# A change to a kernel

A Trainium2 kernel in raw Bass. Each change is traced through the code before it is run; then its result is given, and at the end why.

## The inputs

From the reference program:

~~~python
kernel_name = 'mk_vit_tower_d1_tok_img768_r4_1b4a77'
~~~

The reference program's inputs, by name, type and shape:

~~~text
x: float32 [32, 3, 96, 96]
L0_tok_W_repr: float32 [5, 3]
L0_tok_b_repr: float32 [5]
L0_tok_W_proj: float32 [5, 192, 256]
L0_tok_b_proj: float32 [5, 192]
L0_attn_W_qkv: float32 [2304, 192]
L0_attn_W_out: float32 [192, 768]
L0_ffn_gate_w: float32 [192, 8]
L0_ffn_gate_b: float32 [8]
L0_ffn_w1: float32 [8, 192, 768]
L0_ffn_b1: float32 [8, 768]
L0_ffn_w2: float32 [8, 768, 192]
L0_ffn_b2: float32 [8, 192]
~~~

## The kernel

This version passes the check below. Parts that the changes do not touch are left out, as marked.

~~~python
from contextlib import ExitStack
import numpy as np
import concourse.bass as bass
from concourse import mybir
ALU = mybir.AluOpType
ACT = mybir.ActivationFunctionType
AX = mybir.AxisListType
F32 = mybir.dt.float32
F32R = mybir.dt.float32r
FP16 = mybir.dt.float16
U32 = mybir.dt.uint32
I32 = mybir.dt.int32
IMAGES, CHANNELS, SIDE, PATCH = 32, 3, 96, 16
GRID = SIDE // PATCH
PER_IMAGE = GRID * GRID
TOKENS = IMAGES * PER_IMAGE
REPR, D = 5, 192
# ... lines 18 to 23 stand in the diff
TT = 128
NT = BT // TT
TILES = NB * NT
KX = CHANNELS * PATCH * PATCH // P
DA, DB = 128, 64
PAIRS = HEADS // 2
GROUP = 2
GT = GROUP * PER_IMAGE
NU = TOKENS // GT
HALF = 64
# ... lines 34 to 38 left out
SLOT = 128
FFT = (TOKENS + EXPERTS * (SLOT - 1)) // SLOT
MORE = FFT - EXPERTS
FCH = FF // P
UP = FF + FF // 2 + FCH
SPARE_ROW = TOKENS
FULL = TOKENS // SLOT
# ... lines 46 to 55 stand in the diff
W2_PIECES = [slice(0, 3), slice(3, 5), slice(5, 7), slice(7, EXPERTS)]
W1_FIRST = 6
HELD = 12 * PER_IMAGE
V_SLOTS, P_SLOTS, H_SLOTS, ROW_SLOTS = 6, 4, 7, 4
# ... lines 60 to 62 left out
UNITS = [range(b * BT // GT, (b + 1) * BT // GT) for b in range(NB)]
GROUPS = [[t for t in range(TILES) if last_unit(t) in units] for units in UNITS]
NG = max(len(group) for group in GROUPS)
KNOWN = GROUPS[-1][0]
LN = [(0, t) for t in range(NT)]
for b in range(NB):
    LN += [(0, t) for t in range(NT * (b + 1), NT * (b + 2)) if t < TILES] + [(1, t) for t in GROUPS[b]]
def queries(b):
    return [(w, c, b) for w, c in QK]
def values_of(b):
    return [("v", t, f) for t in range(NT * b, NT * (b + 1)) for f in range(2)]
def middle(b):
# ... lines 75 to 89 stand in the diff
def image_runs(t):
    found, tok = [], t * TT
    while tok < (t + 1) * TT:
        image, at = divmod(tok, PER_IMAGE)
        n = min(PER_IMAGE - at, (t + 1) * TT - tok)
        found.append((tok - t * TT, n, image // GROUP, image % GROUP * HALF + at))
# ... lines 96 to 100 left out
def half_of(image, k):
    at = HALF * ((image + k) % 2)
    return slice(at, at + PER_IMAGE)
def held(b):
    found, tok = [], b * BT
    while tok < (b + 1) * BT:
        n = min(HELD - tok % HELD, (b + 1) * BT - tok)
# ... lines 108 to 114 stand in the diff
            return ctx.enter_context(nc.sbuf_tensor(name, shape, dt))
        def sb_shared(*tensors):
            handles = []
            for i, (name, shape, dt) in enumerate(tensors):
                if i < len(tensors) - 1:
                    with nc.sbuf_tensor(name, shape, dt) as t:
                        handles.append(t)
                else:
                    handles.append(sb(name, shape, dt))
            return handles
        def sem(name):
            return ctx.enter_context(nc.semaphore(name))
        psum = ctx.enter_context(nc.psum_tensor("psum", [P, 8, 512], F32))
        wr_br = sb("wr_br", [P, REPR * CHANNELS + REPR])
        wr, br = wr_br[:, 0:REPR * CHANNELS], wr_br[:, REPR * CHANNELS:]
        bp = sb("bp", [REPR, D])
# ... lines 131 to 149 stand in the diff
                  w2s[0:SPAN, 7, :, :].rearrange("p c d -> p (c d)")[:, 0:p_cols]]
        b2s = sb("b2s", [P, EXPERTS, D])
        wp_scaled = w2s[:, :, :, :].rearrange("p e c d -> p (e c d)")[:, 0:4 * REPR * D].rearrange(
            "p (c h r e) -> p c h r e", c=2, h=2, r=REPR)
        ident = sb("ident", [P, P])
        ones = sb("ones", [P, TT])
        before = sb("before", [TT, TT], FP16)
# ... lines 157 to 173 left out
        kT = kTf[:, 0:PAIRS * HELD].rearrange("p (k n) -> p k n", k=PAIRS)
        probs = kTf[0:SPAN, PAIRS * HELD:].rearrange("p (s n) -> p s n", s=P_SLOTS)
        wp = late[:, 0:2 * REPR * D].rearrange("p (h r e) -> p h r e", h=2, r=REPR)
        oT = sb("oT", [P, PAIRS, BT])
        top = sb("top", [SPAN, 2, HEADS])
        total = sb("total", [SPAN, 2, HEADS])
# ... lines 180 to 190 stand in the diff
        level = sb("level", [TT, NG, EXPERTS])
        chosen = sb("chosen", [TT, NG])
        last_ids = sb("last_ids", [TT, NG, EXPERTS], FP16)
        onehots = sb("onehots", [TT, TILES, EXPERTS], FP16)
        place = sb("place", [TT, NG, EXPERTS])
        ranked = sb("ranked", [TT, (NG + 1) * EXPERTS])
# ... lines 197 to 231 left out
        wq_here = [sem(f"wq_here{i}") for i in range(WQ_PIECES)]
# ... lines 233 to 235 left out
        wo_here = sem("wo_here")
# ... lines 237 to 240 left out
        free = [sem(f"acc_free{i}") for i in ACC]
# ... lines 242 to 244 left out
        small_full, small_free = sem("small_full"), sem("small_free")
# ... lines 246 to 249 left out
        xn_ready = sem("xn_ready")
        xn_hi_ready = sem("xn_hi_ready")
        xnB_ready = sem("xnB_ready")
        rows_ready = sem("rows_ready")
# ... lines 254 to 260 stand in the diff
        ids_full, ids_ready = sem("ids_full"), sem("ids_ready")
        dve_step = sem("dve_step")
        pool_step = sem("pool_step")
# ... lines 264 to 267 left out
        scaled = sem("scaled")
# ... lines 269 to 276 left out
        def acc(bank):
            return psum[:, ACC[bank], :]
        def taken(eng, slot):
            bank, before_it = slot
            eng.wait_ge(free[bank], before_it + 1)
        def all_taken(eng, keys):
            last = {}
# ... lines 284 to 287 left out
        def complete(eng, slot):
            bank, before_it = slot
            eng.wait_ge(full[bank], before_it + 1)
        def block_of(t):
            return [t in group for group in GROUPS].index(True)
        def values_here(eng, u):
            eng.wait_ge(v_here[u % V_SLOTS], 16 * runs_to(u))
        def passed(name, eng):
            eng.sem_inc(waited[name], 1)
        block = ctx.enter_context(nc.Block())
        @block.sync
        def _(sp):
            sp.sem_inc(rows_sent, 16)
            sp.dma_start(wr_br[:, :], reps).then_inc(wp_here[0], 16)
            sp.dma_start(bp[:, :], b_proj).then_inc(br_here, 16)
            for i in range(2):
# ... lines 304 to 315 stand in the diff
            def load_x(b):
                for i in range(NT):
                    sp.wait_ge(xn_ready, NT * (b - 1) + i + 1)
                    sp.dma_start(xb[:, i, :, :], xT[NT * b + i]).then_inc(x_here, 16)
            load_x(1)
            sp.dma_start(w1s[:, 0:W1_FIRST, :], w1_b1[:, 0:W1_FIRST, :]).then_inc(w1_here, 16)
            sp.dma_start(b2s[:, :, :], b2.partition_broadcast(P)).then_inc(b2_here, 16)
            def place_values(b):
                if b > 0:
                    complete(sp, product("at", UNITS[b - 1][-1]))
                for t in range(NT * b, NT * (b + 1)):
                    sp.wait_ge(v_ready, t + 1)
                    for at, n, u, to in RUNS[t]:
                        sp.dma_start(v[to:to + n, u % V_SLOTS, :],
                                     v_tiles[at:at + n, t % NT, :]).then_inc(v_here[u % V_SLOTS], 16)
            def send_rows(b):
                t0, t1 = GROUPS[b][0], GROUPS[b][-1] + 1
                sp.wait_ge(rows_ready, t1 + 1)
                sp.dma_start(table[t0 * TT:t1 * TT, :].rearrange("(t p) d -> p t d", p=TT),
                             rows[:, 0:t1 - t0, :]).then_inc(rows_sent, 16)
            def load_w2(i, ready):
                e = W2_PIECES[i]
                sp.dma_start(w2s[:, e, :, :], w2[:, e, :, :]).then_inc(ready, 16)
# ... lines 339 to 341 left out
            sp.wait_ge(weff_ready[1], 1)
            load_w2(0, w2_here)
            place_values(1)
            sp.wait_ge(xn_ready, TILES)
            sp.dma_start(w1s[:, W1_FIRST:EXPERTS, :], w1_b1[:, W1_FIRST:EXPERTS, :]).then_inc(w1_here, 16)
# ... lines 347 to 353 left out
        def _(pe):
            def into(slot):
                bank, before_it = slot
                pe.wait_ge(free[bank], before_it)
                return acc(bank)
            def tokens(t):
                slot = product("tok", t)
                dst = into(slot)
                pe.wait_ge(x_here, 16 * NT * (t // NT + 1))
                for k in range(KX):
                    mm = pe.matmul(dst[0:TT, 0:D], xb[:, t % NT, k, :], weff[:, k // 2, k % 2, :],
                                   start=(k == 0), stop=(k == KX - 1))
                mm.then_inc(full[slot[0]], 1)
            def turn(slot, src, at, col):
                dst = into(slot)
                pe.transpose(dst[0:DA, 0:TT], src[:, at, col:col + DA], ident[0:TT, 0:TT])
                pe.transpose(dst[0:DB, TT:2 * TT], src[:, at, col + DA:col + D],
                             ident[0:TT, 0:TT]).then_inc(full[slot[0]], 1)
# ... lines 372 to 380 stand in the diff
                return mm
            def heads(which, c, b):
                slot = product(which, c, b)
                dst = into(slot)
                col = (0 if which == "q" else HD) + c * P
                cs = slice(col, col + P)
                split_product(dst[:, 0:BT], [
                    (wqA_hi[:, cs], xnA_hi), (wqA_hi[:, cs], xnA_lo), (wqA_lo[:, cs], xnA_hi),
                    (wqB[:, cs], xnB), (wqB[:, cs], xnB_lo2)]).then_inc(full[slot[0]], 1)
            def values(t, f):
# ... lines 391 to 398 stand in the diff
            def scores(u):
                pe.wait_ge(sc_free, u + 1)
                for c in range(PAIRS):
                    for i in range(GROUP):
                        t0 = (u * GT + i * PER_IMAGE) % HELD
                        for k in range(2):
                            heads_ = slice(DH * k, DH * (k + 1))
                            mm = pe.matmul(psum[half_of(i, k), SIDE_BANKS[k], c * PER_IMAGE:(c + 1) * PER_IMAGE],
                                           qT[heads_, c, t0:t0 + PER_IMAGE], kT[heads_, c, t0:t0 + PER_IMAGE],
                                           start=True, stop=True)
                mm.then_inc(sc_full, 1)
            def turn_probs(u):
# ... lines 411 to 413 left out
                if u == UNITS[b][0]:
                    pe.wait_ge(small_free, 2 * b + 1)
                for c in range(PAIRS):
                    to = slice(c * PER_IMAGE, (c + 1) * PER_IMAGE)
                    for k in range(2):
                        cols = slice((k * PAIRS + c) * PER_IMAGE, (k * PAIRS + c + 1) * PER_IMAGE)
                        for i in range(GROUP):
                            half = half_of(i, k)
                            mm = pe.matmul(psum[HALF * i:HALF * i + PER_IMAGE, TR_BANKS[k], to],
                                           probs[half, u % P_SLOTS, cols], ident[half, half], start=True, stop=True)
                mm.then_inc(tr_full, 1)
            def attend(u):
                slot = product("at", u)
                dst = into(slot)
                pe.wait_ge(tr_free, u + 2)
                values_here(pe, u)
                for c in range(PAIRS):
                    for k in range(2):
                        j = 2 * c + k
                        mm = pe.matmul(dst[DH * k:DH * (k + 1), c * GT:(c + 1) * GT],
                                       v[0:SPAN, u % V_SLOTS, j * DH:(j + 1) * DH],
                                       probsT[u % 2][:, j * GT:(j + 1) * GT],
                                       start=True, stop=True)
                mm.then_inc(full[slot[0]], 1)
            def project(t):
# ... lines 439 to 460 stand in the diff
                if b == NB - 1:
                    pe.matmul(psum[0:TT, SMALL_BANK, 0:n * EXPERTS], ident[0:TT, 0:TT],
                              filled[:, :].unsqueeze(1).to_broadcast([TT, n, EXPERTS]), start=True, stop=False)
                pe.wait_ge(onehot_ready, b + 1)
                dst, tiles = psum[0:TT, SMALL_BANK, :], [onehots[:, t, :] for t in GROUPS[b]]
                for t in range(n):
                    col = t * EXPERTS
# ... lines 468 to 470 left out
                    mm = pe.matmul(dst[:, col:col + EXPERTS], before[:, :], tiles[t], start=(t == 0 and b < NB - 1),
                                   stop=(b < NB - 1 or t == n - 1))
                if b == NB - 1:
                    mm.then_inc(small_full, 1)
                    dst = psum[0:TT, TOTALS_BANK, :]
                col = n * EXPERTS
                for t in range(n):
                    mm = pe.matmul(dst[:, col:col + EXPERTS], all1[:, :], tiles[t],
                                   start=(t == 0), stop=(t == n - 1))
                mm.then_inc(totals_full if b == NB - 1 else small_full, 1)
            def first_lists(t0, t1):
                for i in range(t0, t1):
                    known = i < KNOWN
                    mm = pe.matmul(psum[:, IDS_BANK, 0:EXPERTS],
# ... lines 485 to 487 left out
                if t1 == TILES:
                    mm.then_inc(ids_full, 1)
            def keep_clock(n, bank):
                for _ in range(n):
                    pe.transpose(psum[:, bank, 0:P], ident[:, :], ident[:, :])
# ... lines 493 to 495 left out
            dst = into(slot)
# ... lines 497 to 502 left out
            pe.matmul(dst[0:TT, 0:D], ones[0:REPR, :], bp[:, :], start=False, stop=True).then_inc(full[slot[0]], 1)
# ... lines 504 to 510 left out
            for c in (0, 2, 1):
                pe.wait_ge(weff_ready[c], 1)
                for t in range(NT):
                    slot = product("tok", t)
                    for i in range(2):
                        mm = pe.matmul(acc(slot[0])[0:TT, 0:D], xb[:, t, 2 * c + i, :],
# ... lines 517 to 526 stand in the diff
            all_taken(pe, [("xt", t) for t in range(NT)])
            for n, key in enumerate(QK):
                if n == QK_FIRST:
# ... lines 530 to 538 stand in the diff
                if b == 0:
                    pe.wait_ge(wq_hi_ready, 6)
                    pe.wait_ge(wq_split, 6)
# ... lines 542 to 555 left out
            def middle_block(b):
                u, n, rows_of = UNITS[b][0], NT * (b + 1), GROUPS[b]
                def products(c0, c1):
                    for key in queries(b + 1)[c0:c1]:
                        heads(*key)
# ... lines 561 to 573 left out
                project(rows_of[0])
                attend(u + 3)
                turn_tokens(n + 2)
                attend(u + 4)
# ... lines 578 to 596 stand in the diff
                all_taken(pe, queries(b))
                scores(u)
# ... lines 599 to 617 left out
                turn_probs(u + 4)
                attend(u + 3)
# ... lines 620 to 637 stand in the diff
                middle_block(b)
                values_and_scores(b + 1)
            middle_block(NB - 2)
            last_block(NB - 1)
            keep_clock(6, TR_BANK)
# ... lines 643 to 647 left out
            def more_lists():
                pe.wait_ge(in_tile_ready, 1)
                for i in range(TILES):
                    mm = pe.matmul(psum[:, MORE_BANK, 0:MORE], at_slot[:, i, :], in_tile[:, i, :],
                                   start=(i == 0), stop=(i == TILES - 1))
                mm.then_inc(ids_full, 1)
            def turn_x(j):
                dst = psum[:, FX_BANKS[j % 2], :]
# ... lines 656 to 658 left out
                pe.transpose(dst[0:DB, SLOT:2 * SLOT], xg[j % 4][:, D + DA:2 * D], ident[:, :]).then_inc(fxt_full, 1)
            def up(j, between=None):
# ... lines 661 to 664 left out
                for c in range(FCH):
                    at = c // 2 * P
# ... lines 667 to 671 left out
                for c in range(FCH):
                    at, half = c // 2 * P, slice(DB * (c % 2), DB * (c % 2 + 1))
                    mm = pe.matmul(psum[:, 2 * p2 + c % 2, at:at + SLOT], w[half, FF + at:FF + at + P],
                                   fxB[p2][half, :], start=False, stop=(c >= FCH - 2))
                mm.then_inc(up_full, 1)
            def down(j):
# ... lines 678 to 690 left out
                for c in range(FCH):
                    if c % 2 == 0:
                        pe.wait_ge(hid_ready, FCH // 2 * j + c // 2 + 1)
                    mm = pe.matmul(psum[:, Y_BANKS[j % 2], 0:D], hidT[j % 2][:, c * P:(c + 1) * P],
# ... lines 695 to 707 left out
        def _(act):
# ... lines 709 to 713 left out
            for c in (2, 1):
                for r in range(REPR):
                    s = r * CHANNELS + c
                    ins = act.activation(wp_scaled[:, c - 1, :, r, :], wp[:, :, r, :], ACT.Identity,
# ... lines 718 to 724 left out
            def round_wqA(i):
                act.wait_ge(wq_here[i], 32)
                act.copy(piece(wqA_hi, i), piece(wqA_in, i)).then_inc(wq_hi_ready, 1)
            def round_wqB(i):
                act.wait_ge(wq_here[i], 32)
                act.copy(piece(wqB[0:DB, :], i), piece(wqB_in[0:DB, :], i)).then_inc(wq_hi_ready, 1)
# ... lines 731 to 733 left out
            for t in range(NT):
# ... lines 735 to 737 left out
                act.copy(h[:, t, :], acc(slot[0])[0:TT, 0:D]).then_inc(free[slot[0]], 1)
            def take_xn_hi(t):
# ... lines 740 to 742 left out
                toks = slice(t % NT * TT, (t % NT + 1) * TT)
                act.copy(xnA_hi[:, toks], src[:, 0:TT])
                act.copy(xnB[0:DB, toks], src[0:DB, TT:2 * TT]).then_inc(xn_hi_ready, 1)
                act.wait_ge(xn_hi_ready, t + 1)
                act.copy(xnB[DB:2 * DB, toks], xnB[0:DB, toks]).then_inc(xnB_ready, 1)
            def take(w, c, b):
                slot = product(w, c, b)
                complete(act, slot)
                for to, tokens in held(b):
                    cp = act.copy((qT if w == "q" else kT)[:, c, to], acc(slot[0])[:, tokens])
                cp.then_inc(free[slot[0]], 1)
# ... lines 754 to 757 left out
            def take_v(t, f):
                slot = product("v", t, f)
                if f == 0 and t >= NT:
# ... lines 761 to 766 stand in the diff
                    act.sem_inc(v_ready, 1)
            def take_probs(u):
                act.wait_ge(tr_full, u + 1)
                for i in range(GROUP):
                    keys = slice(HALF * i, HALF * i + PER_IMAGE)
                    dst = probsT[u % 2][keys, :].rearrange("p (c k m n) -> p m k c n", c=PAIRS, k=2, m=GROUP)
                    cp = act.copy(dst[:, i, :, :, :],
                                  psum[keys, TR_BANKS[0]:TR_BANKS[1] + 1, 0:WIDTH // 2].rearrange(
                                      "p k (c n) -> p k c n", c=PAIRS))
                cp.then_inc(tr_free, 1)
            def take_attended(u):
                slot = product("at", u)
                complete(act, slot)
                src = acc(slot[0])[:, 0:WIDTH].rearrange("p (c n) -> p c n", c=PAIRS)
                at = u * GT % BT
                n = min(GT, BT - at)
                cp = act.copy(oT[:, :, at:at + n], src[:, :, 0:n])
# ... lines 784 to 795 stand in the diff
                take(*key, 0)
                if n == 3:
# ... lines 798 to 813 left out
            def middle_block(b):
                u, n, rows_of = UNITS[b][0], NT * (b + 1), GROUPS[b]
                def products(c0, c1):
                    for key in queries(b + 1)[c0:c1]:
                        take(*key)
# ... lines 819 to 823 left out
                        take_xn_hi(n + i)
                take_probs(u + 4)
# ... lines 826 to 839 stand in the diff
                exponentials(u)
                take_v(t, 1)
# ... lines 842 to 853 left out
                take_attended(u + 1)
                exponentials(u + 5)
# ... lines 856 to 865 stand in the diff
                        act.activation(rows[:, i0, D:2 * D], rows[:, i0, 0:D], ACT.Identity, bias=shift[:, :],
                                       scale=rstd[:, 1, i0:i0 + 1]).then_inc(rows_ready, 1)
                    act.wait_ge(rows_ready, r + i1 + 1)
                    act.dma_start(table[(r + i0) * TT:(r + i1) * TT, :].rearrange("(t p) d -> p t d", p=TT),
                                  rows[:, i0:i1, :]).then_inc(rows_sent, 16)
# ... lines 871 to 879 left out
            def take_w1(j):
# ... lines 881 to 885 left out
                act.copy(w1_of(j), w1s[:, bass.ds(e, 1), :].rearrange("p o f -> p (o f)")).then_inc(w1_ready, 1)
# ... lines 887 to 900 left out
        def _(dve):
            steps = [0]
            def own(ins):
                ins.then_inc(dve_step, 1)
                steps[0] += 1
                dve.wait_ge(dve_step, steps[0])
            def layernorm_stats(src, kind, t):
                own(dve.bn_stats(stats[:, kind, t, :], src))
                passed("dve", dve)
                dve.bn_aggr(mv[:, kind, t, :], stats[:, kind, t, :]).then_inc(ln_stats, 1)
            def layernorm(dst, src, kind, t):
                return dve.tensor_scalar(dst, src, mv[:, kind, t, 0:1], rstd[:, kind, t:t + 1],
                                         ALU.subtract, ALU.mult)
            def normed(kind, t):
                dve.wait_ge(ln_rstd, LN.index((kind, t)) + 1)
            def take_tokens(t):
                slot = product("tok", t)
                complete(dve, slot)
# ... lines 919 to 928 stand in the diff
                src = acc(slot[0])
                toks = slice(t % NT * TT, (t % NT + 1) * TT)
                dve.tensor_tensor(xnA_lo[:, toks], src[:, 0:TT], xnA_hi[:, toks], ALU.subtract)
                dve.tensor_tensor(xnB_lo[:, toks], src[0:DB, TT:2 * TT], xnB[0:DB, toks],
                                  ALU.subtract).then_inc(free[slot[0]], 1)
            def split_wqA(i):
                dve.wait_ge(wq_hi_ready, 2 * i + 1)
                dve.tensor_tensor(piece(wqA_lo, i), piece(wqA_in, i), piece(wqA_hi, i),
                                  ALU.subtract).then_inc(wq_split, 1)
            def split_wqB(i):
                dve.wait_ge(wq_hi_ready, 2 * i + 2)
                dve.tensor_tensor(piece(wqB[DB:2 * DB, :], i), piece(wqB_in[0:DB, :], i), piece(wqB[0:DB, :], i),
                                  ALU.subtract).then_inc(wq_split, 1)
            def over_sides(a):
                return a.rearrange("p (k c) -> p k c", k=2)
            def soften(u):
# ... lines 945 to 948 left out
                dve.tensor_tensor(probs[:, u % P_SLOTS, :].rearrange("p (k c n) -> p k c n", k=2, c=PAIRS), sc,
                                  most.unsqueeze(3).to_broadcast([SPAN, 2, PAIRS, PER_IMAGE]),
                                  ALU.subtract).then_inc(sc_free, 1)
            def normalise(u):
# ... lines 953 to 956 left out
                dve.tensor_tensor(ex, ex, share[:, u % 2, :].unsqueeze(2).to_broadcast([SPAN, HEADS, PER_IMAGE]),
                                  ALU.mult).then_inc(probs_ready, 1)
            dve.sem_inc(rows_ready, 1)
            dve.sem_inc(fx_ready, 1)
            dve.sem_inc(y_ready, 1)
            dve.memset(xnB_lo2[DB:2 * DB, :].bitcast(F32), 0.0)
            dve.memset(psum[:, SIDE_BANKS[0]:TR_BANKS[1] + 1, 0:WIDTH // 2], 0.0).then_inc(sc_free, 1)
            dve.wait_ge(wp_here[0], 32)
            dve.wait_ge(wp_here[1], 16)
            for r in range(REPR):
# ... lines 967 to 969 left out
                else:
                    ins = dve.scalar_tensor_tensor(weff[:, 0, :, :], wp[:, :, r, :], wr[:, s:s + 1],
# ... lines 972 to 976 left out
            for n, c in enumerate((2, 1)):
# ... lines 978 to 982 left out
                dve.tensor_tensor(weff[:, c, :, :], part[:, :, 0, :], part[:, :, 4, :], ALU.add).then_inc(weff_ready[c], 1)
            split_wqA(0)
            split_wqB(0)
            for t in range(NT):
# ... lines 987 to 990 left out
                dve.tensor_scalar(veps[:, 0, t:t + 1], mv[:, 0, t, 1:2], EPS, None, ALU.add).then_inc(ln_stats, 1)
# ... lines 992 to 1005 left out
            def take_ranks(b):
                cols = (len(GROUPS[b]) + 1) * EXPERTS
                dve.wait_ge(small_full, b + 1)
                own(dve.tensor_copy(ranked[:, 0:cols], psum[0:TT, SMALL_BANK, 0:cols]))
                dve.sem_inc(small_free, 1)
            def soften_all(b):
# ... lines 1012 to 1016 left out
                    take_ranks(b - 1)
                soften(u + 2)
# ... lines 1019 to 1034 stand in the diff
            def finish_row(t):
# ... lines 1036 to 1050 stand in the diff
                    normed(1, GROUPS[b][-1])
                    dve.scalar_tensor_tensor(shift[:, :], mv[:, 1, n - 1, 0:1], -1.0, rstd[:, 1, n - 1:n],
                                             ALU.mult, ALU.mult).then_inc(shift_ready, 1)
                for i, t in enumerate(GROUPS[b]):
                    normed(1, t)
                    ins = dve.scalar_tensor_tensor(lg[:, i, :], lg[:, i, :], rstd[:, 1, i:i + 1], gate_bias[:, :],
# ... lines 1057 to 1062 left out
            def choose_experts(b):
                n = len(GROUPS[b])
                own(dve.tensor_reduce(lgmax[:, 0:n], lg[:, 0:n, :], AX.X, ALU.max))
                for i in range(n):
                    ins = dve.scalar_tensor_tensor(level[:, i, :], lg[:, i, :], lgmax[:, i:i + 1], order[:, :],
# ... lines 1068 to 1072 left out
                dve.sem_inc(onehot_ready, 1)
# ... lines 1074 to 1086 left out
            def slots_of_tokens(b):
                for i, t in enumerate(GROUPS[b]):
                    ins = dve.tensor_scalar(at_slot[:, t, :], iota[:, :], slot_f[:, i:i + 1], left[:, t:t + 1],
# ... lines 1090 to 1106 left out
            def middle_block(b):
                u, n, rows_of = UNITS[b][0], NT * (b + 1), GROUPS[b]
# ... lines 1109 to 1114 left out
                normalise(u + 4)
                take_tokens(n + 2)
                normalise_tokens(n + 1)
# ... lines 1118 to 1123 stand in the diff
                take_o(rows_of[1])
                finish_row(rows_of[1])
                if b > 0:
                    place_tokens(b - 1)
                for t in rows_of[2:]:
# ... lines 1129 to 1132 left out
            def last_block(b):
# ... lines 1134 to 1141 left out
                normalise(u + 2)
                soften(u + 4)
                normalise(u + 3)
# ... lines 1145 to 1150 stand in the diff
                take_o(r + 1)
                finish_row(r + 1)
                place_tokens(b - 1)
# ... lines 1154 to 1165 left out
                dve.tensor_scalar(ids[:, 0:EXPERTS], psum[:, IDS_BANK, 0:EXPERTS], -1.0, float(TOKENS), ALU.mult,
                                  ALU.add).then_inc(ids_ready, 1)
# ... lines 1168 to 1193 left out
            def take_x(j):
# ... lines 1195 to 1197 left out
                for k in range(2):
                    cp = dve.tensor_copy(fxB[j % 2][k * DB:(k + 1) * DB, :], src[0:DB, SLOT:2 * SLOT])
                cp.then_inc(fx_ready, 1)
                if j < EXPERTS:
                    b2 = b2s[:, j, :]
                else:
# ... lines 1204 to 1206 left out
                    b2 = b2s[:, bass.ds(e, 1), :].rearrange("p o d -> p (o d)")
                dve.tensor_tensor(res[j % 4], xg[j % 4][:, 0:D], b2, ALU.add).then_inc(res_ready, 1)
            def finish(j):
# ... lines 1210 to 1212 left out
                dve.tensor_tensor(yo[j % 4], psum[:, Y_BANKS[j % 2], 0:D], res[j % 4], ALU.add).then_inc(y_ready, 1)
# ... lines 1214 to 1217 left out
            dve.tensor_scalar(ids[:, EXPERTS:FFT], psum[:, MORE_BANK, 0:MORE], -1.0, float(TOKENS), ALU.mult,
                              ALU.add).then_inc(ids_ready, 1)
# ... lines 1220 to 1224 left out
        def _(pool):
            pools = [0]
            def own(ins):
                ins.then_inc(pool_step, 1)
                pools[0] += 1
                pool.wait_ge(pool_step, pools[0])
            pool.sem_inc(yo_free, 4)
            pool.memset(ones[:, :], 1.0)
            own(pool.memset(ident[:, :], 0.0))
            pool.affine_select(out=ident[:, :], in_=ident[:, :], compare_op=ALU.not_equal, fill=1.0, base=0,
                               pattern=[[-1, P]], channel_multiplier=1).then_inc(ident_ready, 1)
# ... lines 1236 to 1242 left out
            pool.memset(ids[:, :], 0)
            pool.iota(iota_i[:, :], pattern=[[1, SLOT]], base=0, channel_multiplier=0)
            own(pool.iota(left_i[:, :], pattern=[[-TT, TILES]], base=TOKENS, channel_multiplier=-1))
# ... lines 1246 to 1252 stand in the diff
                                            ).then_inc(warm_here, 16)
                    pool.wait_ge(warm_here, 16)
                pool.wait_ge(ln_stats, n + 1)
# ... lines 1256 to 1261 left out
            pool.wait_ge(rows_sent, 16 * NB + 32)
# ... lines 1263 to 1273 left out
            for j in range(FFT):
# ... lines 1275 to 1280 left out
                if j >= 2:
                    pool.wait_ge(out_sent[(j - 2) % 4], 16 * ((j - 2) // 4 + 1))
                    pool.sem_inc(yo_free, 1)
            for j in (FFT - 2, FFT - 1):
                pool.wait_ge(out_sent[j % 4], 16 * (j // 4 + 1))
def kernel(x, L0_tok_W_repr, L0_tok_b_repr, L0_tok_W_proj, L0_tok_b_proj, L0_attn_W_qkv, L0_attn_W_out,
# ... lines 1287 to 1290 left out
    arrays = {
        "xT": np.asarray(x).reshape(IMAGES, CHANNELS, GRID, 2, half, GRID, PATCH)
        .transpose(4, 6, 1, 3, 0, 2, 5).reshape(P, KX, TILES, TT).transpose(2, 0, 1, 3),
# ... lines 1294 to 1301 stand in the diff
            np.asarray(L0_ffn_w1)[:, 0:DA].transpose(1, 0, 2),
            np.asarray(L0_ffn_w1)[:, DA:D].reshape(EXPERTS, DB, FCH // 2, 2, P).transpose(3, 1, 0, 2, 4)
            .reshape(2 * DB, EXPERTS, FF // 2),
            np.asarray(L0_ffn_b1).reshape(EXPERTS, FCH, P).transpose(2, 0, 1)], axis=2),
        "w2": np.asarray(L0_ffn_w2).reshape(EXPERTS, FCH, P, D).transpose(2, 0, 1, 3),
# ... lines 1307 to 1317 left out
~~~

## The check

Each version is built for the chip and then run in the instruction-level simulator with its race detector on. The run must end, and the outputs must be finite and agree with the reference within bounds. A version can fail by a data race, a semaphore race, a deadlock, NaN or inf, wrong values, a read of memory that it has not written, or a refusal by the build. The simulator fills memory that was never written with NaN and refuses most reads of bytes that still belong to an earlier tile.

## Change 1, to the kernel above

~~~diff
--- before.py
+++ after.py
@@ -18,6 +18,7 @@
 HEADS, DH = 12, 64
 HD = HEADS * DH
 EXPERTS, FF = 8, 768
+QKV = 3 * HD + EXPERTS
 P = 128
 NB = 3
 BT = TOKENS // NB
@@ -46,10 +47,10 @@
 WQ_PIECES = 3
 def piece(a, i):
     if i == 2:
-        return a[:, 2 * HD:3 * HD]
+        return a[:, 2 * HD:QKV]
     return a[:, 0:2 * HD].rearrange("p (w c) -> p w c", w=2)[:, :, slice(0, 2 * P) if i == 0 else slice(2 * P, HD)]
 ACC = [0, 1, 2, 3]
-SIDE_BANKS, TR_BANKS, SMALL_BANK = (4, 5), (6, 7), 7
+SIDE_BANKS, TR_BANKS, SMALL_BANK, GATE_AT = (4, 5), (6, 7), 7, 256
 TR_BANK = TR_BANKS[0]
 IDS_BANK, TOTALS_BANK, MORE_BANK, FX_BANKS, Y_BANKS = 4, 5, 6, (7, 4), (5, 6)
 QK = [("q", 0), ("k", 0), ("q", 1), ("k", 1)] + [("q", c) for c in range(2, PAIRS)] + [("k", c) for c in range(2, PAIRS)]
@@ -75,15 +76,14 @@
     u, n, o, qk = UNITS[b][0], NT * (b + 1), GROUPS[b], queries(b + 1)
     return ([("tok", n), ("tok", n + 1), ("at", u), ("tok", n + 2), ("xt", n), ("at", u + 1), ("xt", n + 1),
              ("at", u + 2), ("o", o[0]), ("at", u + 3), ("xt", n + 2), ("at", u + 4), ("o", o[1])]
-            + qk[0:2] + [("gt", o[0])] + qk[2:3] + [("o", t) for t in o[2:]] + qk[3:5] + [("gt", o[1])] + qk[5:8]
-            + [("gt", t) for t in o[2:]] + qk[8:])
+            + qk[0:3] + [("o", t) for t in o[2:]] + qk[3:])
 U0, O0 = UNITS[-1][0], GROUPS[-1][0]
 PRODUCTS = [("bias",)] + [("tok", t) for t in range(NT)] + [("xt", t) for t in range(NT)] + queries(0) + values_of(0)
 for b in range(NB - 1):
     PRODUCTS += middle(b) + (values_of(b + 1) if b + 1 < NB - 1 else [])
 PRODUCTS += values_of(NB - 1)[0:5] + [("at", U0)] + values_of(NB - 1)[5:] + [
-    ("at", U0 + 1), ("o", O0), ("at", U0 + 2), ("at", U0 + 3), ("o", O0 + 1), ("at", U0 + 4), ("gt", O0),
-    ("at", U0 + 5), ("o", O0 + 2), ("gt", O0 + 1), ("o", O0 + 3), ("gt", O0 + 2), ("gt", O0 + 3)]
+    ("at", U0 + 1), ("o", O0), ("at", U0 + 2), ("at", U0 + 3), ("o", O0 + 1), ("at", U0 + 4),
+    ("at", U0 + 5), ("o", O0 + 2), ("o", O0 + 3)]
 def product(*key):
     n = PRODUCTS.index(key)
     return n % len(ACC), n // len(ACC)
@@ -108,7 +108,7 @@
         found.append((slice(tok % HELD, tok % HELD + n), slice(tok - b * BT, tok - b * BT + n)))
         tok += n
     return found
-def build(nc, xT, w_proj, reps, b_proj, w_qkv, w_out, gate_w, gate_b, w1_b1, w2, b2, out):
+def build(nc, xT, w_proj, reps, b_proj, w_qkv, w_out, w_outT, gate_w, gate_b, w1_b1, w2, b2, out):
     table = nc.dram_tensor("token_table", [TOKENS + 1, 2 * D], F32, kind="Internal").ap()
     with ExitStack() as ctx:
         def sb(name, shape, dt=F32):
@@ -131,19 +131,20 @@
         late_r, late = sb_shared(("late_r", [P, EXPERTS * FF], F32R), ("late", [P, EXPERTS * FF], F32))
         v_cols, p_cols = V_SLOTS * HD, 2 * WIDTH
         v = late[:, 0:v_cols].rearrange("p (g c) -> p g c", g=V_SLOTS)
-        xrA = late[:, v_cols + p_cols:v_cols + p_cols + ROW_SLOTS * TT]
         bias = sb("bias", [TT, D])
-        wq_in, wq_parts = sb_shared(("wq_in", [P, 4, 3 * HD], F32), ("wq_parts", [P, 4, 3 * HD], F32R))
+        wq_in, wq_parts = sb_shared(("wq_in", [P, 4, QKV], F32), ("wq_parts", [P, 4, QKV], F32R))
         wqA_hi, wqA_lo, wqB = [wq_parts[:, i, :] for i in range(3)]
         wqA_in, wqB_in = wq_in[:, 1, :], wq_in[:, 3, :]
-        v_tiles = wqB_in[0:TT, :].rearrange("p (t c) -> p t c", t=NT)
-        wo = sb("wo", [P, PAIRS, D])
+        v_tiles = wqB_in[0:TT, 0:3 * HD].rearrange("p (t c) -> p t c", t=NT)
+        wo = sb("wo", [P, PAIRS, D + EXPERTS])
         gwA = sb("gwA", [DA, EXPERTS])
-        gwB = sb("gwB", [DB, EXPERTS])
+        gwB = sb("gwB", [2 * DB, EXPERTS])
         gate_bias = sb("gate_bias", [TT, EXPERTS])
         minus_sum = sb("minus_sum", [TT, EXPERTS])
         w1s = sb("w1s", [P, EXPERTS, UP])
         w2_r, w2s = sb_shared(("w2_r", [P, EXPERTS, FCH * D], F32R), ("w2s", [P, EXPERTS, FCH, D], F32))
+        woT = w2s[:, 3, :, :].rearrange("p c d -> p (c d)")
+        woT_A, woT_B = woT[:, 0:HD], woT[:, HD:HD + HD // 2]
         weff = w2s[:, 5, :, :].rearrange("p (c h) e -> p c h e", c=CHANNELS)
         xnA_lo, xnB_lo2 = w2_r[:, 6, 0:BT], w2_r[:, 6, BT:2 * BT]
         probsT = [late[0:SPAN, v_cols:v_cols + p_cols],
@@ -180,11 +181,15 @@
         share = sb("share", [SPAN, 2, HEADS])
         rows = sb("rows", [TT, ROW_SLOTS, 2 * D])
         xn = rows[:, :, D:2 * D]
-        xrB = sb("xrB", [DB, ROW_SLOTS * TT])
-        stats = sb("stats", [TT, 2, NG, 6])
-        mv = sb("mv", [TT, 2, NG, 2])
-        veps = sb("veps", [TT, 2, NG])
-        rstd = sb("rstd", [TT, 2, NG])
+        stats = sb("stats", [TT, 2, TILES, 6])
+        mv = sb("mv", [TT, 2, TILES, 2])
+        veps = sb("veps", [TT, 2, TILES])
+        rstd = sb("rstd", [TT, 2, TILES])
+        xn_gate = sb("xn_gate", [TT, TILES, EXPERTS])
+        std = sb("std", [TT, NG])
+        h_mean = sb("h_mean", [TT, NG, EXPERTS])
+        h_gate = sb("h_gate", [TT, NG, EXPERTS])
+        raw = sb("raw", [TT, NG, EXPERTS])
         lg = sb("lg", [TT, NG, EXPERTS])
         lgmax = sb("lgmax", [TT, NG])
         order = sb("order", [TT, EXPERTS])
@@ -254,7 +259,7 @@
         shift_ready = sem("shift_ready")
         onehot_ready = sem("onehot_ready")
         rows_sent = sem("rows_sent")
-        gate_full, sums_full = sem("gate_full"), sem("sums_full")
+        gw_here, woT_here, sums_full, wo_ready = sem("gw_here"), sem("woT_here"), sem("sums_full"), sem("wo_ready")
         at_rank_ready, totals_full = sem("at_rank_ready"), sem("totals_full")
         warm_here = sem("warm_here")
         in_tile_ready = sem("in_tile_ready")
@@ -304,12 +309,20 @@
                 sp.dma_start(wp[:, i, :, :], w_proj[:, i, :, :]).then_inc(wp_here[i], 16)
             for t in range(NT):
                 sp.dma_start(xb[:, t, :, :], xT[t]).then_inc(x_here, 16)
-            for i in range(WQ_PIECES):
+            def load_wq(i):
                 sp.dma_start(piece(wqA_in, i), piece(w_qkv[0:DA, :], i)).then_inc(wq_here[i], 16)
                 sp.dma_start(piece(wqB_in[0:DB, :], i), piece(w_qkv[DA:D, :], i)).then_inc(wq_here[i], 16)
-            sp.dma_start(wo[:, :, :], w_out).then_inc(wo_here, 16)
-            sp.dma_start(gwA[:, :], gate_w[0:DA, :]).then_inc(wo_here, 16)
-            sp.dma_start(gwB[0:DB, :], gate_w[DA:D, :]).then_inc(wo_here, 16)
+            load_wq(0)
+            load_wq(1)
+            sp.dma_start(gwA[:, :], gate_w[0:DA, :]).then_inc(gw_here, 16)
+            for m in range(2):
+                sp.dma_start(gwB[DB * m:DB * (m + 1), :], gate_w[DA:D, :]).then_inc(gw_here, 16)
+            sp.dma_start(woT_A, w_outT[0:DA, :]).then_inc(woT_here, 16)
+            for m in range(2):
+                sp.dma_start(woT_B[DB * m:DB * (m + 1), :],
+                             w_outT[DA:D, m * (HD // 2):(m + 1) * (HD // 2)]).then_inc(woT_here, 16)
+            load_wq(2)
+            sp.dma_start(wo[:, :, 0:D], w_out).then_inc(wo_here, 16)
             sp.dma_start(gate_bias[:, :], gate_b.partition_broadcast(TT)).then_inc(wo_here, 16)
             sp.wait_ge(consts_ready, 1)
             sp.dma_start(table[SPARE_ROW:SPARE_ROW + 1, :], zeros[:, :]).then_inc(inits_out, 16)
@@ -372,9 +385,6 @@
             def turn_tokens(t):
                 pe.wait_ge(xn_ready, t + 1)
                 turn(product("xt", t), xn, t % NT, 0)
-            def turn_rows(t):
-                taken(pe, product("o", t))
-                turn(product("gt", t), rows, t - GROUPS[block_of(t)][0], 0)
             def split_product(dst, parts):
                 for i, (lhsT, rhs) in enumerate(parts):
                     mm = pe.matmul(dst, lhsT, rhs, start=(i == 0), stop=(i == len(parts) - 1))
@@ -391,8 +401,9 @@
                 slot = product("v", t, f)
                 dst = into(slot)
                 col, at = 2 * HD + f * (HD // 2), t % NT * TT
-                cs, toks = slice(col, col + HD // 2), slice(at, at + TT)
-                split_product(dst[0:TT, 0:HD // 2], [
+                n = HD // 2 + f * EXPERTS
+                cs, toks = slice(col, col + n), slice(at, at + TT)
+                split_product(dst[0:TT, 0:n], [
                     (xnA_hi[:, toks], wqA_hi[:, cs]), (xnA_lo[:, toks], wqA_hi[:, cs]),
                     (xnA_hi[:, toks], wqA_lo[:, cs]), (xnB[:, toks], wqB[:, cs]),
                     (xnB_lo2[:, toks], wqB[:, cs])]).then_inc(full[slot[0]], 1)
@@ -439,22 +450,14 @@
                 slot = product("o", t)
                 dst = into(slot)
                 taken(pe, product("at", last_unit(t)))
+                if t == 0:
+                    pe.wait_ge(wo_here, 32)
+                    pe.wait_ge(wo_ready, 1)
                 at = t % NT * TT
                 for c in range(PAIRS):
-                    mm = pe.matmul(dst[0:TT, 0:D], oT[:, c, at:at + TT], wo[:, c, :],
+                    mm = pe.matmul(dst[0:TT, 0:D + EXPERTS], oT[:, c, at:at + TT], wo[:, c, :],
                                    start=(c == 0), stop=(c == PAIRS - 1))
                 mm.then_inc(full[slot[0]], 1)
-            def gate(b, i0, i1, tells):
-                if i0 == 0:
-                    pe.wait_ge(small_free, 2 * b + 1)
-                for i in range(i0, i1):
-                    bank = TOTALS_BANK if b == NB - 1 and i == NG - 1 else SMALL_BANK
-                    dst = psum[0:TT, bank, i * EXPERTS:(i + 1) * EXPERTS]
-                    taken(pe, product("gt", GROUPS[b][i]))
-                    pe.matmul(dst, xrA[:, i * TT:(i + 1) * TT], gwA[:, :], start=True, stop=False)
-                    mm = pe.matmul(dst, xrB[:, i * TT:(i + 1) * TT], gwB[:, :], start=False, stop=True)
-                if tells:
-                    mm.then_inc(gate_full, 1)
             def ranks(b):
                 n = len(GROUPS[b])
                 pe.wait_ge(small_free, 2 * b + 2)
@@ -517,10 +520,25 @@
                                        weff[:, c, i, :], start=False, stop=(c == 1 and i == 1))
                     if c == 1:
                         mm.then_inc(full[slot[0]], 1)
-            for t, turns in enumerate((10, 0, 6)):
-                keep_clock(turns, TR_BANK)
-                turn_tokens(t)
+            def gate_columns(c0, c1):
+                for c in range(c0, c1):
+                    pe.matmul(psum[:, SMALL_BANK, GATE_AT + c * EXPERTS:GATE_AT + (c + 1) * EXPERTS],
+                              woT_A[:, c * P:(c + 1) * P], gwA[:, :], start=True, stop=True)
+            def gate_columns_low():
+                for c in range(PAIRS // 2):
+                    for m in range(2):
+                        at, rows_ = GATE_AT + (PAIRS + c) * EXPERTS, slice(DB * m, DB * (m + 1))
+                        pe.matmul(psum[:, (SMALL_BANK, TR_BANK)[m], at:at + EXPERTS], woT_B[rows_, c * P:(c + 1) * P],
+                                  gwB[rows_, :], start=True, stop=True)
             keep_clock(10, TR_BANK)
+            turn_tokens(0)
+            turn_tokens(1)
+            pe.wait_ge(gw_here, 48)
+            pe.wait_ge(woT_here, 48)
+            gate_columns(0, 2)
+            turn_tokens(2)
+            gate_columns(2, PAIRS)
+            gate_columns_low()
             pe.wait_ge(xnB_ready, NT)
             pe.wait_ge(wq_hi_ready, 2)
             pe.wait_ge(wq_split, 2)
@@ -530,9 +548,8 @@
                     pe.wait_ge(wq_hi_ready, 4)
                     pe.wait_ge(wq_split, 4)
                 heads(*key, 0)
-            pe.wait_ge(wo_here, 64)
             pe.matmul(psum[0:TT, SMALL_BANK, 0:EXPERTS], ones[:, :], gwA[:, :], start=True, stop=False)
-            pe.matmul(psum[0:TT, SMALL_BANK, 0:EXPERTS], ones[0:DB, :], gwB[:, :], start=False,
+            pe.matmul(psum[0:TT, SMALL_BANK, 0:EXPERTS], ones[0:DB, :], gwB[0:DB, :], start=False,
                       stop=True).then_inc(sums_full, 1)
             def values_and_scores(b):
                 u, t = UNITS[b][0], NT * b
@@ -578,19 +595,10 @@
                 project(rows_of[1])
                 all_taken(pe, [("xt", t) for t in range(n, n + NT)])
                 pe.wait_ge(xnB_ready, n + NT)
-                products(0, 2)
-                turn_rows(rows_of[0])
-                products(2, 3)
+                products(0, 3)
                 for t in rows_of[2:]:
                     project(t)
-                products(3, 5)
-                turn_rows(rows_of[1])
-                products(5, 8)
-                for t in rows_of[2:]:
-                    turn_rows(t)
-                products(8, 11)
-                gate(b, 0, len(rows_of), True)
-                products(11, 12)
+                products(3, 12)
             def last_block(b):
                 u, t, r = UNITS[b][0], NT * b, GROUPS[b][0]
                 values(t, 0)
@@ -620,18 +628,14 @@
                 project(r + 1)
                 turn_probs(u + 5)
                 attend(u + 4)
-                turn_rows(r)
+                keep_clock(2, TR_BANK)
                 attend(u + 5)
                 project(r + 2)
-                turn_rows(r + 1)
                 project(r + 3)
-                gate(b, 0, 2, False)
-                turn_rows(r + 2)
+                keep_clock(14, TR_BANK)
+                taken(pe, product("o", r + 2))
                 first_lists(0, KNOWN)
-                turn_rows(r + 3)
-                gate(b, 2, 3, True)
-                gate(b, 3, 4, True)
-                keep_clock(20, TR_BANK)
+                keep_clock(14, TR_BANK)
                 ranks(b)
             values_and_scores(0)
             for b in range(NB - 2):
@@ -761,6 +765,8 @@
                     values_here(act, last_unit(t - NT))
                 complete(act, slot)
                 cp = act.copy(v_tiles[:, t % NT, f * (HD // 2):(f + 1) * (HD // 2)], acc(slot[0])[0:TT, 0:HD // 2])
+                if f == 1:
+                    cp = act.copy(xn_gate[:, t, :], acc(slot[0])[0:TT, HD // 2:HD // 2 + EXPERTS])
                 cp.then_inc(free[slot[0]], 1)
                 if f == 1:
                     taken(act, slot)
@@ -784,12 +790,6 @@
                 if n < GT:
                     cp = act.copy(oT[:, :, 0:GT - n], src[:, :, n:GT])
                 cp.then_inc(free[slot[0]], 1)
-            def take_rows(t):
-                slot = product("gt", t)
-                at = (t - GROUPS[block_of(t)][0]) * TT
-                complete(act, slot)
-                act.copy(xrA[:, at:at + TT], acc(slot[0])[:, 0:TT])
-                act.copy(xrB[0:DB, at:at + TT], acc(slot[0])[0:DB, TT:2 * TT]).then_inc(free[slot[0]], 1)
             for t in range(NT):
                 take_xn_hi(t)
             for n, key in enumerate(QK):
@@ -826,14 +826,7 @@
                 take_attended(u + 3)
                 take_xn_hi(n + 2)
                 take_attended(u + 4)
-                products(0, 2)
-                take_rows(rows_of[0])
-                products(2, 5)
-                take_rows(rows_of[1])
-                products(5, 8)
-                for t in rows_of[2:]:
-                    take_rows(t)
-                products(8, 12)
+                products(0, 12)
             def last_block(b):
                 u, t, r = UNITS[b][0], NT * b, GROUPS[b][0]
                 take_v(t, 0)
@@ -856,10 +849,7 @@
                 for i in range(2, 5):
                     take_probs(u + i + 1)
                     take_attended(u + i)
-                take_rows(r)
                 take_attended(u + 5)
-                for i in range(1, NG):
-                    take_rows(r + i)
                 for i0, i1 in ((0, NG - 1), (NG - 1, NG)):
                     if i1 == NG:
                         act.wait_ge(shift_ready, 1)
@@ -919,10 +909,10 @@
                 dve.tensor_tensor(h[:, t % H_SLOTS, :], acc(slot[0])[0:TT, 0:D], bias[:, :],
                                   ALU.add).then_inc(free[slot[0]], 1)
                 taken(dve, slot)
-                layernorm_stats(h[:, t % H_SLOTS, :], 0, t % NT)
+                layernorm_stats(h[:, t % H_SLOTS, :], 0, t)
             def normalise_tokens(t):
                 normed(0, t)
-                layernorm(xn[:, t % NT, :], h[:, t % H_SLOTS, :], 0, t % NT).then_inc(xn_ready, 1)
+                layernorm(xn[:, t % NT, :], h[:, t % H_SLOTS, :], 0, t).then_inc(xn_ready, 1)
             def take_xn_lo(t):
                 slot = product("xt", t)
                 dve.wait_ge(xn_hi_ready, t + 1)
@@ -1019,16 +1009,25 @@
                 normalise(u + 1)
                 soften(u + 3)
                 normalise(u + 2)
-            dve.wait_ge(wo_here, 64)
+            dve.wait_ge(wo_here, 32)
             dve.wait_ge(sums_full, 1)
+            def gate_part(bank, c0, n):
+                return psum[:, bank, GATE_AT + c0 * EXPERTS:GATE_AT + (c0 + n) * EXPERTS].rearrange("p (c e) -> p c e", c=n)
             dve.tensor_scalar(order[:, :], iota[:, 0:EXPERTS], -1.0, float(EXPERTS), ALU.mult, ALU.add)
-            own(dve.tensor_scalar(minus_sum[:, :], psum[0:TT, SMALL_BANK, 0:EXPERTS], -1.0, None, ALU.mult))
+            dve.tensor_scalar(minus_sum[:, :], psum[0:TT, SMALL_BANK, 0:EXPERTS], -1.0, None, ALU.mult)
+            own(dve.tensor_copy(wo[:, :, D:D + EXPERTS], gate_part(SMALL_BANK, 0, PAIRS)))
+            for m in range(2):
+                cols = wo[:, m * (PAIRS // 2):(m + 1) * (PAIRS // 2), D:D + EXPERTS]
+                ins = dve.tensor_tensor(cols, cols, gate_part((SMALL_BANK, TR_BANK)[m], PAIRS, PAIRS // 2), ALU.add)
+            own(ins)
+            dve.sem_inc(wo_ready, 1)
             dve.sem_inc(small_free, 1)
             soften_all(0)
             def take_o(t):
                 slot, i = product("o", t), t - GROUPS[block_of(t)][0]
                 complete(dve, slot)
-                dve.tensor_tensor(rows[:, i, 0:D], acc(slot[0])[0:TT, 0:D], h[:, t % H_SLOTS, :],
+                dve.tensor_tensor(rows[:, i, 0:D], acc(slot[0])[0:TT, 0:D], h[:, t % H_SLOTS, :], ALU.add)
+                dve.tensor_tensor(raw[:, i, :], acc(slot[0])[0:TT, D:D + EXPERTS], h_gate[:, i, :],
                                   ALU.add).then_inc(free[slot[0]], 1)
                 taken(dve, slot)
                 layernorm_stats(rows[:, i, 0:D], 1, i)
@@ -1036,15 +1035,21 @@
                 i = t - GROUPS[block_of(t)][0]
                 normed(1, t)
                 layernorm(rows[:, i, D:2 * D], rows[:, i, 0:D], 1, i).then_inc(rows_ready, 1)
+            def residual_logits(b):
+                group, n = slice(GROUPS[b][0], GROUPS[b][-1] + 1), len(GROUPS[b])
+                taken(dve, product("v", GROUPS[b][-1], 1))
+                dve.tensor_tensor(std[:, 0:n], veps[:, 0, group], rstd[:, 0, group], ALU.mult)
+                own(dve.tensor_tensor(h_mean[:, 0:n, :], minus_sum[:, :].unsqueeze(1).to_broadcast([TT, n, EXPERTS]),
+                                      mv[:, 0, group, 0:1].to_broadcast([TT, n, EXPERTS]), ALU.mult))
+                own(dve.tensor_tensor(h_gate[:, 0:n, :], xn_gate[:, group, :],
+                                      std[:, 0:n].unsqueeze(2).to_broadcast([TT, n, EXPERTS]), ALU.mult))
+                own(dve.tensor_tensor(h_gate[:, 0:n, :], h_gate[:, 0:n, :], h_mean[:, 0:n, :], ALU.subtract))
             def gate_logits(b):
                 n, last = len(GROUPS[b]), b == NB - 1
                 for i, t in enumerate(GROUPS[b]):
-                    alone = last and i == n - 1
-                    dve.wait_ge(gate_full, b + 2 if alone else b + 1)
                     dve.wait_ge(ln_stats, LN.index((1, t)) + 1)
-                    bank = TOTALS_BANK if alone else SMALL_BANK
-                    ins = dve.scalar_tensor_tensor(lg[:, i, :], minus_sum[:, :], mv[:, 1, i, 0:1],
-                                                   psum[0:TT, bank, i * EXPERTS:(i + 1) * EXPERTS], ALU.mult, ALU.add)
+                    ins = dve.scalar_tensor_tensor(lg[:, i, :], minus_sum[:, :], mv[:, 1, i, 0:1], raw[:, i, :],
+                                                   ALU.mult, ALU.add)
                 own(ins)
                 dve.sem_inc(small_free, 1)
                 if last:
@@ -1118,6 +1123,7 @@
                 normalise_tokens(n + 2)
                 take_xn_lo(n)
                 take_xn_lo(n + 1)
+                residual_logits(b)
                 take_o(rows_of[0])
                 take_xn_lo(n + 2)
                 finish_row(rows_of[0])
@@ -1145,6 +1151,7 @@
                 soften(u + 5)
                 normalise(u + 4)
                 normalise(u + 5)
+                residual_logits(b)
                 dve.wait_ge(rows_sent, 16 * b + 16)
                 take_o(r)
                 finish_row(r)
@@ -1246,7 +1253,7 @@
             pool.affine_select(out=before[:, :], in_=before[:, :], compare_op=ALU.is_gt, fill=0.0, base=0,
                                pattern=[[1, TT]], channel_multiplier=-1).then_inc(consts_ready, 1)
             for n, (kind, t) in enumerate(LN):
-                i = t % NT if kind == 0 else t - GROUPS[block_of(t)][0]
+                i = t if kind == 0 else t - GROUPS[block_of(t)][0]
                 if n == len(LN) - NG:
                     pool.indirect_dma_start(out=bias[:, :], out_offset=None, in_=b_proj,
                                             in_offset=bass.IndirectOffsetOnAxis(ap=ids[:, 0:1], axis=0)
@@ -1294,8 +1301,9 @@
         "w_proj": np.asarray(L0_tok_W_proj).reshape(REPR, D, 2, P).transpose(3, 2, 0, 1),
         "reps": np.tile(np.r_[np.asarray(L0_tok_W_repr).reshape(-1), np.asarray(L0_tok_b_repr)], (P, 1)),
         "b_proj": np.asarray(L0_tok_b_proj),
-        "w_qkv": np.asarray(L0_attn_W_qkv).T,
+        "w_qkv": np.concatenate([np.asarray(L0_attn_W_qkv).T, np.asarray(L0_ffn_gate_w)], axis=1),
         "w_out": np.asarray(L0_attn_W_out).T.reshape(PAIRS, P, D).transpose(1, 0, 2),
+        "w_outT": np.asarray(L0_attn_W_out),
         "gate_w": np.asarray(L0_ffn_gate_w),
         "gate_b": np.asarray(L0_ffn_gate_b),
         "w1_b1": np.concatenate([
~~~

### Trace

1. Hunks in order.
 - `QKV = 3 * HD + EXPERTS` = 2312; `piece(a, 2)` now ends at 2312; `GATE_AT` = 256.
 - `PRODUCTS` loses every `("gt", ...)`.
 - `build` gains `w_outT`; `xrA` goes; `wq_in` is widened; `wo` becomes `[P, 6, 200]`; `gwB` becomes 128 rows; `woT`, `woT_A`, `woT_B` are new views of `w2s[:, 3]`.
 - `xrB` goes; statistics are indexed by TILES; `xn_gate`, `std`, `h_mean`, `h_gate`, `raw` are new.
 - Semaphores: `gate_full` goes; `gw_here`, `woT_here`, `wo_ready` come.
 - sync: `load_wq` is reordered and DMAs into `gwB` halves, `woT_A`, `woT_B` are added.
 - PE: `turn_rows` and `gate` go; `values` is 392 wide for f=1; `project` is 200 wide; `gate_columns` writes bank 7 and `gate_columns_low` banks 7 and 6; `last_block` gets `keep_clock(2, TR_BANK)` and two of 14.
 - ACT: `take_v` also copies `xn_gate`; `take_rows` goes.
 - DVE: fills `wo[:, :, 192:200]`, adds `residual_logits`, and changes `gate_logits`.
 - gpsimd: index `i = t` for kind 0. Host arrays follow.

2. Product order: every removed `gt` key also loses its `turn_rows` and `take_rows`, so `n % 4` and `n // 4` renumber consistently for PE, ACT and DVE. In the last block PE issues at U0+4, at U0+5, o O0+2, o O0+3, the printed list order. This closes.

3. Widths: `values` with f=1 runs from 2*768+384 = 1920 for 392 columns to 2312 = QKV, which fits a 512-column bank. `project` writes 200 columns. `v_tiles` takes 2304 columns, 3 × 768, so its view is exact. These close.

4. PSUM for gate columns: the early DVE memset covers columns 0 to WIDTH//2 = 216, and the new columns lie at 256 + 8c, at most 256 + 72 = 328. Each matmul is `start=True, stop=True`; the Trainium skill's PSUM page says `first_mm` clears bits and not data, so earlier columns survive. The low pairs on partitions 0-63 and 64-127 go to banks 7 and 6, so two row tiles are not put into one bank. DVE reads both banks after `sums_full`, whose matmul comes later in PE order. `turn_probs(0)` waits for `small_free` ≥ 1, which follows the DVE reads. This closes.

5. `wo` columns 192:200: DVE copies them, waits through `own`, adds two halves, and raises `wo_ready`. `project(0)` waits for `wo_ready` 1 and `wo_here` 32, matching the two remaining DMAs. This closes.

6. Is `h_gate` ready before `take_o`? `residual_logits(b)` waits `taken(dve, product("v", last, 1))`, which follows the `xn_gate` copy on ACT; the removed `gate_full` waits guarded only the removed PSUM reads. `small_free` is still raised once by `gate_logits` and once by `take_ranks`. This closes on the printed lines.

7. Who else owns `w2s[:, 3]`? `w2s` is `[P, 8, 6, 192]`, so each expert takes FCH*D = 1152 columns, and expert 3 is flat columns 3456 to 4608. `woT_A` is 3456 to 4224 and `woT_B` is 4224 to 4608. The view `wp_scaled` is `"p (e c d)"[:, 0:4 * REPR * D]` = columns 0 to 3840. The two overlap in 3456 to 3840.
 Which `wp_scaled` entries lie there? In `(c h r e)` the strides are 1920, 960, 192. Index c=1, h=1, r=3 starts at 1920 + 960 + 576 = 3456; r=4 starts at 3648 and ends at 3840. ACT runs `for c in (2, 1)`, `for r in range(REPR)` and writes `wp_scaled[:, c - 1, :, r, :]`; for c=2 with r=3 and r=4 it writes both h halves, thus exactly those 384 columns. DVE then sums these parts to form `weff[:, 2]` (the part expression is partly left out, but the ACT writes alone suffice).

8. Does anything order `woT_A` after them? sync issues `wr_br`, `bp`, `wp`, `xT`, `load_wq(0)`, `load_wq(1)`, `gwA`, two `gwB`, then `sp.dma_start(woT_A, w_outT[0:DA, :])`. The first printed wait on sync is `sp.wait_ge(consts_ready, 1)`, after all of these. Neither `weff_ready` nor an ACT semaphore stands before the DMA. In the other direction, `woT_here` is waited for only on PE, at `pe.wait_ge(woT_here, 48)`, so ACT and DVE are not held back by it.
 By contrast `load_w2(0, ...)`, which overwrites experts 0 to 2 in the same view, stands behind `sp.wait_ge(weff_ready[1], 1)`. The DMA write into columns 3456 to 3840 on all 128 partitions is therefore unordered against ACT's write of the same bytes, as well as later use of them. Either outcome damages something: the gate columns get scaled projection weights, or `weff[:, 2]` gets rows of the output weights. The Trainium skill's DMA page makes the completion semaphore the author's ordering, and none is used here.

9. `keep_clock(2, TR_BANK)` in `last_block`: PE order is `turn_probs(u + 5)`, `attend(u + 4)`, `keep_clock(2, TR_BANK)`, `attend(u + 5)`. With u = 10, `turn_probs(15)` writes banks 6 and 7, columns 0 to 216. `keep_clock` transposes into bank 6, columns 0:128, on all partitions. ACT's `take_probs(15)` reads banks 6 and 7 in those columns.
 Is that read finished first? `attend(14)` waits for `tr_free` ≥ 16. `attend(15)` needs 17 with only 16 `take_probs` calls, so one increment is initial, and 16 means `take_probs(14)`. Its `into` waits for the consumer of `("o", O0)`, on DVE. Neither covers `take_probs(15)`. This is a second unordered access, with a bank conflict between PE and ACT. The later runs of 14 come after `attend(15)` and are covered.

10. Two faults stand, both unordered accesses. The earlier one is `woT_A` over `wp_scaled`, met at start-up and unordered on every schedule; the later is `keep_clock` against `take_probs(15)`. The forecast is that the race detector stops this version with a data race, most likely in `w2s` expert 3, before any value comparison.

Verdict before the run: it fails with a data race (chance of passing: 4 in 100).

### Result

The version failed with a data race.

~~~text
RaceCondition: Single-core race (core 0)
WRITE(w2s) without proper synchronization with prior op WRITE(w2s) which is Activation instruction #5, but this WRITE is only synchronized with Activation instructions through #0. The current op is SDMA packets on HWDGE queue of SP (qSPDynamicHW) engines 0,1,2,3,4,5,6,7,8,9,10,11,12,13,14,15 (#14 on engine 0).
Prior Instruction I-2776 : ACT Activation out=[dt.float32@w2s_set+2496:[[9216, 128], [960, 2], [1, 192]]] in=[dt.float32@late_set+576:[[6144, 128], [960, 2], [1, 192]], 0, dt.float32@wr_br_set+11:[[20, 128], [1, 1]], 0] func=ActivationFunctionType.Identity  update:S[scaled]++1
Current Instruction I-67 :  SP DMACopy out=[dt.float32@w2s_set+3456:[[9216, 128], [1, 768]]] in=[dt.float32@w_outT_set:[[768, 128], [1, 768]]] queue=qSPDynamicHW mode=Copy oob_is_err=True cce_op=AluOpType.bypass single_packet=False ant_dge_precooked=True  update:S[woT_here]+=16
~~~

## Trying a fix

Steps 7 and 8 found it: I-67 is the `woT_A` DMA, columns 3456 to 4224; I-2776 is ACT's r=3, c=2 write, whose second run starts at 2496 + 960 = 3456. `weff_ready[1]` must precede the DMA. Step 9's `keep_clock(2, TR_BANK)` moves behind `attend(u + 5)`.

~~~diff
--- before.py
+++ after.py
@@ -318,4 +318,5 @@
             for m in range(2):
                 sp.dma_start(gwB[DB * m:DB * (m + 1), :], gate_w[DA:D, :]).then_inc(gw_here, 16)
+            sp.wait_ge(weff_ready[1], 1)
             sp.dma_start(woT_A, w_outT[0:DA, :]).then_inc(woT_here, 16)
             for m in range(2):
@@ -629,6 +630,6 @@
                 turn_probs(u + 5)
                 attend(u + 4)
+                attend(u + 5)
                 keep_clock(2, TR_BANK)
-                attend(u + 5)
                 project(r + 2)
                 project(r + 3)
~~~

DVE raises `weff_ready[1]` last, after it has consumed both scaled parts, so the wait covers ACT's writes and DVE's reads. Nothing printed on that path needs a DMA behind the wait, so no cycle is expected. `attend(u + 5)` waits for `tr_free` 17, hence for `take_probs(15)`. The remaining risk is an owner of `w2s` expert 3, or a use of renumbered state, in left-out lines. Chance of passing: 80 in 100.

The patched version passed the check.

The run confirms that the patched version passes as a whole; it was not run on a chip. The new wait cures the overlap, since the `woT_A` write now follows ACT's writes. That `weff_ready[1]` must precede the DMA is stricter than the overlap needs: the shared columns hold only parts for c=2, and DVE raises `weff_ready[2]` at their sum, one pass before `weff_ready[1]`. Which bytes each sum reads stands partly in left-out lines; the run found no race there. It gives up an overlap: `woT_B`, `load_wq(2)` and `wo` queue behind it too, though none of them shares the scaled columns. `keep_clock(2, TR_BANK)` no longer stands between the two attends, and no run tested that move alone.

## Why change 1 failed

Bytes with two owners need an order from the old owner's last write and read to the new owner's write; on separate engines only a semaphore gives it, as the Trainium skill's architecture page says. Before the change `woT` did not exist, and `load_w2(0, w2_here)` stood behind `weff_ready[1]`.

The second fault has the same rule in PSUM: PE may rewrite bank 6 only after `take_probs(15)` has read it. Before the change no `keep_clock` stood between `turn_probs(u + 5)` and `attend(u + 5)`.

On a chip. The start-up overlap is exposed too. DMA data that lands between ACT's write and DVE's sum would spoil the parts of `weff[:, 2]`; ACT data written after the DMA would spoil the gate columns. Not run.

The trace in hindsight. Steps 7 and 8 decided it: the overlap 3456 to 3840, and no wait ahead of the `woT_A` DMA.

Step 7 has one false phrase: "writes both h halves, thus exactly those 384 columns". Both halves for r=3 and r=4 make 768 columns; only h=1 lies in 3456 to 3840, and h=0 lies in 2496 to 2880. The overlap itself is right. Step 8 says too much with "Either outcome damages something": a DMA that lands after DVE has summed the parts would spoil neither, though it is still unordered. Its closing "none is used here" is also wrong as worded: the DMA raises the completion semaphore `woT_here`, and PE waits for it. What is missing is a wait before the DMA is issued, for ACT's writes and DVE's reads.

Step 9's second fault likely stands: `attend(u + 4)` waits for `tr_free` 16, and `take_probs(15)` supplies the 17th count. The initial increment is inferred there, not printed. In the patched version `keep_clock(2, TR_BANK)` follows `attend(u + 5)`, which waits for that count; no run shows that race by itself.

To carry over. When a change parks a new DMA target in a borrowed slice of a shared buffer, list every flat view of that buffer with its first and last columns, and look for a wait on the issuing queue between the old writers and readers and the new DMA.
